# A change to a kernel

A Trainium2 kernel in raw Bass. Each change is traced through the code before it is run; then its result is given, and at the end why.

## The inputs

From the reference program:

~~~python
kernel_name = 'mk_macaron_d2_jaxref_r8_6fb5b3'
~~~

The reference program's inputs, by name, type and shape:

~~~text
L0_attn_x: float32 [1, 2048, 256]
L0_attn_w_q_a: float32 [256, 192]
L0_attn_q_a_ln: float32 [192]
L0_attn_w_q_b: float32 [192, 3072]
L0_attn_w_kv_a: float32 [256, 128]
L0_attn_kv_a_ln: float32 [64]
L0_attn_w_kv_b: float32 [64, 4096]
L0_attn_w_out: float32 [2048, 256]
L0_ffn_W_r: float32 [256, 1]
L0_ffn_b_r: float32 [1]
L0_ffn_W1: float32 [256, 1024]
L0_ffn_b1: float32 [1024]
L0_ffn_W2: float32 [1024, 256]
L0_ffn_b2: float32 [256]
L0_ffn_position_ids: int32 [4, 512]
L0_ffn_cache_position: int32 [512]
L1_attn_Wq: float32 [256, 256]
L1_attn_Wk: float32 [256, 256]
L1_attn_Wv: float32 [256, 256]
L1_attn_Wo: float32 [256, 256]
L1_ffn_factors: float32 [8, 256, 256]
L1_ffn_bias: float32 [256]
~~~

## The kernel

This version passes the check below. Parts that the changes do not touch are left out, as marked.

~~~python
import numpy as np
from contextlib import ExitStack
import concourse.bass as bass
from concourse import mybir
F32 = mybir.dt.float32
F32R = mybir.dt.float32r
BF16 = mybir.dt.bfloat16
ALU = mybir.AluOpType
ACT = mybir.ActivationFunctionType
AX = mybir.AxisListType
P = 128
TOKENS = 2048
DIM = 256
NT = TOKENS // P
ND = DIM // P
CH = 512
NCH = TOKENS // CH
TPC = CH // P
# ... lines 19 to 22 left out
QL, KL = 192, 64
DN, DR, DV = 128, 64, 128
DQ = DN + DR
# ... lines 26 to 28 left out
KT_PER_PAIR = sum(TPC * (j + 1) for j in range(NCH))
H1, D1 = 16, 16
SCALE1 = 1.0 / float(np.sqrt(DIM))
GROUP = 4
# ... lines 33 to 40 left out
    before = (row[:, None] < row[None, :]).astype(np.float32)
# ... lines 42 to 60 left out
class Core:
# ... lines 62 to 71 left out
        self.before = self.square[:, 1, :]
# ... lines 73 to 77 left out
    def sb(self, name, shape, dt, ctx=None):
        return (ctx or self.ctx).enter_context(self.nc.sbuf_tensor(name, shape, dt))
    def sem(self, name):
        s = self.nc.alloc_semaphore(name)
        self.step_semaphores.append(s)
# ... lines 83 to 120 left out
class Turn:
    def __init__(self, core, tag, source, target, banks, source_complete=False):
        self.core, self.source, self.target, self.banks = core, source, target, banks
        self.source_ready = None if source_complete else core.sem(f"{tag}_source_ready")
        self.turned = core.sem(f"{tag}_turned")
        self.evac_dve = core.sem(f"{tag}_evac_dve")
        self.evac_act = core.sem(f"{tag}_evac_act")
    def place(self, b):
        c, d = divmod(b, ND)
        return self.target[:, d, c * CH:(c + 1) * CH]
    def vector(self, dve):
        for b in range(0, 2 * NCH, 2):
            dve.wait_ge(self.turned, b + 1)
            self.core.nc.vector.tensor_copy(self.place(b), self.banks[b % len(self.banks)][:]).then_inc(self.evac_dve, 1)
    def scalar(self, act):
        for b in range(1, 2 * NCH, 2):
            act.wait_ge(self.turned, b + 1)
            self.core.nc.scalar.activation(self.place(b), self.banks[b % len(self.banks)][:], ACT.Copy).then_inc(self.evac_act, 1)
    def tensor(self, pe):
        nc, n = self.core.nc, len(self.banks)
        for b in range(2 * NCH):
# ... lines 142 to 149 left out
            last.then_inc(self.turned, 1)
# ... lines 151 to 164 left out
        self.turn = Turn(core, tag, xn, xn_t, banks)
# ... lines 166 to 193 left out
def routed_ffn_stage(core, tag):
    nc, inp, x = core.nc, core.inp, core.x
    with ExitStack() as ctx:
        def sb(name, shape, dt=F32):
            return core.sb(f"{tag}_{name}", shape, dt, ctx)
# ... lines 199 to 213 left out
        bank = [ctx.enter_context(nc.psum_tensor(f"{tag}_bank{i}", [P, CH], F32)) for i in range(8)]
# ... lines 215 to 219 left out
        with nc.Block() as block:
# ... lines 221 to 231 left out
            def _(dve):
# ... lines 233 to 279 left out
                for t in range(NT):
                    dve.wait_ge(s["scattered"], t // 2 + 1)
                    half = bank[(t // 2) % 2 * 4][:, (t % 2) * DIM:(t % 2 + 1) * DIM]
# ... lines 283 to 286 left out
            def _(act):
# ... lines 288 to 300 left out
                for c in range(1, NCH, 2):
                    act.wait_ge(s["onehot_turned"], c + 1)
                    nc.scalar.activation(onehot_t[:, TPC * c:TPC * (c + 1), :],
                                         bank[4 + c][:].rearrange("p (t q) -> p t q", q=P), ACT.Copy).then_inc(s["onehot_t_act"], 1)
            @block.tensor
            def _(pe):
                norm.tensor(pe)
                pe.wait_ge(s["wide_ready"], 1)
                for c in range(NCH):
                    norm.turn.wait_chunk(pe, c)
# ... lines 311 to 359 left out
def mixed_ffn_stage(core, tag, out=None):
    nc, x, inp = core.nc, core.x, core.inp
    with ExitStack() as ctx:
        first = not core.mixed_ready
# ... lines 364 to 367 left out
        bank = [ctx.enter_context(nc.psum_tensor(f"{tag}_bank{i}", [P, CH], F32)) for i in range(8)]
# ... lines 369 to 371 left out
        with nc.Block() as block:
# ... lines 373 to 405 left out
            def _(pe):
# ... lines 407 to 409 left out
                for b in range(NT // 2):
                    norm.turn.wait_chunk(pe, 2 * b // TPC)
# ... lines 412 to 432 left out
def wait(engine, sem, value):
    if not isinstance(value, int) or value > 0:
        engine.wait_ge(sem, value)
def latent_attention_stage(core):
    with ExitStack() as ctx:
        def sb(name, shape, dt=F32):
            return core.sb(f"lat_{name}", shape, dt, ctx)
# ... lines 440 to 444 left out
def latent_projections(core, qa_t, key_hi, key_lo, latent):
    nc, inp = core.nc, core.inp
    W = QL + KL + DR
    with ExitStack() as ctx:
        def sb(name, shape, dt=F32):
            return core.sb(f"latp_{name}", shape, dt, ctx)
# ... lines 451 to 458 left out
        bank = [ctx.enter_context(nc.psum_tensor(f"latp_bank{i}", [P, CH], F32)) for i in range(8)]
# ... lines 460 to 463 left out
        with nc.Block() as block:
# ... lines 465 to 472 left out
            def _(dve):
# ... lines 474 to 486 left out
                half = DR // 2
# ... lines 488 to 511 left out
            def _(act):
# ... lines 513 to 523 left out
                for c in range(NCH):
                    act.wait_ge(s["key_turned"], c + 1)
                    nc.scalar.activation(key_hi[:, c * CH:(c + 1) * CH], bank[c][:], ACT.Copy).then_inc(s["key_hi_done"], 1)
                for c in range(NCH):
                    act.wait_ge(s["q_turned"], c + 1)
                    nc.scalar.activation(qa_t[:, 0, c * CH:(c + 1) * CH], bank[4 + c][:], ACT.Copy).then_inc(s["q_copied"], 1)
                act.wait_ge(s["q_copied"], NCH)
            @block.tensor
            def _(pe):
                norm.tensor(pe)
                pe.wait_ge(s["loaded"], 80)
                for t in range(NT):
                    norm.turn.wait_chunk(pe, t // TPC)
# ... lines 537 to 559 left out
def key_tiles(j):
    return TPC * (j + 1)
STEPS_BEFORE = [sum(key_tiles(i) for i in range(j)) for j in range(NCH)]
def latent_schedule(first, last):
    events, side_uses = [], 0
# ... lines 565 to 568 left out
    for j in range(NCH):
        steps = key_tiles(j)
        slots = [[] for _ in range(steps)]
        main = []
# ... lines 573 to 577 left out
        for n, event in enumerate(main):
# ... lines 579 to 588 left out
        for n, event in enumerate(side):
# ... lines 590 to 592 left out
        for kt in range(steps):
            events.append(("scores", j, kt))
            events += slots[kt][:len(slots[kt]) // 2] if kt % 2 else slots[kt]
            if kt % 2:
                if kt > 1:
                    events.append(("values", j, kt // 2 - 1))
                elif not (first and j == 0):
                    events += [("values", j - 1, key_tiles((j - 1) % NCH) // 2 - 1), ("drain", j - 1)]
# ... lines 601 to 608 left out
LATENT_EPILOGUE = ([("values", -1, key_tiles(NCH - 1) // 2 - 1), ("drain", -1), ("sums", -1)]
                   + [("project", -1, i) for i in range(TPC)])
def latent_heads(core, qa_t, key_hi, key_lo, latent):
# ... lines 612 to 616 left out
    with ExitStack() as ctx:
        def sb(name, shape, dt=F32):
            return core.sb(f"lath_{name}", shape, dt, ctx)
# ... lines 620 to 627 left out
        query = sb("query", [P, CH])
        query_hi, query_lo = sb("query_hi", [P, NCH, 2, CH], F32R), sb("query_lo", [P, NCH, 2, CH], F32R)
        maxima = sb("maxima", [P, 2, TPC, NCH])
        row_max = sb("row_max", [P, 2, TPC])
        shift_diag = sb("shift_diag", [P, 2, TPC, P], F32R)
        shift = sb("shift", [P, 2, 2, CH])
# ... lines 634 to 640 left out
        out_bank = ctx.enter_context(nc.psum_tensor("lath_out", [P, CH], F32))
        sum_bank = ctx.enter_context(nc.psum_tensor("lath_sum", [P, CH], F32))
        end_bank = ctx.enter_context(nc.psum_tensor("lath_end", [P, CH], F32))
        side_bank = ctx.enter_context(nc.psum_tensor("lath_side", [P, CH], F32))
        names = ("tables_loaded q_kv_loaded out_loaded vector_constants"
# ... lines 646 to 649 left out
                 " drained end_done end_free inverse_ready first_added").split()
# ... lines 651 to 670 left out
        def side_use(pair, local, prologue):
            return local if prologue else pair * (NCH * 5) + PROLOGUE_SIDE + local
        with nc.Block() as block:
            @block.sync
            def _(sp):
# ... lines 676 to 680 left out
                with sp.Fori(1, PAIRS) as pair:
# ... lines 682 to 686 left out
                    sp.wait_ge(s["side_free"], side_use(pair - 1, 0, False) + 1)
# ... lines 688 to 690 left out
            def _(pe):
                def run(events, pair, prologue=False):
                    for kind, *a in events:
                        if kind == "scores":
                            j, kt = a
                            for h in range(2):
# ... lines 697 to 700 left out
                                diagonal = kt - TPC * j
                                q0 = max(diagonal, 0) * P
# ... lines 703 to 710 left out
                        elif kind == "values":
                            j, m = a
                            nj = j % NCH
                            steps = key_tiles(nj)
# ... lines 715 to 717 left out
                            for kt in (2 * m, 2 * m + 1):
                                q0 = max(kt - TPC * nj, 0) * P
                                for h in range(2):
                                    nc.tensor.matmul(out_bank[64 * h:64 * h + 64, q0:CH], latent[:, kt, 0:KL],
                                                     probs[:, 2 * (kt % 4) + h, q0:CH], start=(kt == 0), stop=(kt == steps - 1))
                            for kt in (2 * m, 2 * m + 1):
                                q0 = max(kt - TPC * nj, 0) * P
                                for h in range(2):
# ... lines 726 to 728 left out
                                    last = nc.tensor.matmul(sum_bank[row:row + 32, q0:CH], core.ones[:, 0:32],
                                                            probs[:, 2 * (kt % 4) + h, q0:CH],
                                                            start=(kt == 0 or (kt == 1 and nj > 0)), stop=(kt >= steps - 2))
                            last.then_inc(s["values_done"], 1)
                        elif kind == "maxima":
                            j, h, i, kc = a
                            nj = j % NCH
                            v = maxima_unit(pair, j, h, i, kc)
                            if i == 0 and kc == 0:
                                wait(pe, s["query_hi_done"], 2 * chunk(pair, j) + h + 1)
                            wait(pe, s["maxima_taken"], v - 1)
                            width = (i + 1) * P if kc == nj else CH
                            bank = max_bank[(i * (nj + 1) + kc) % 2]
                            mm = nc.tensor.matmul(bank[:, 0:width], query_hi[:, nj, h, i * P:(i + 1) * P],
                                                  key_hi[:, kc * CH:kc * CH + width], start=True, stop=(kc < nj))
                            if kc == nj:
                                mm = nc.tensor.matmul(bank[:, width - P:width], core.ident_b, core.mask_qk, start=False, stop=True)
                            mm.then_inc(s["maxima_done"], 1)
                        elif kind == "spread":
                            j, h, local = a
                            d = 2 * chunk(pair, j) + h
                            wait(pe, s["side_free"], side_use(pair, local, prologue))
                            wait(pe, s["diag_ready"], d + 1)
                            nc.tensor.matmul(side_bank[:], ones_r[:], shift_diag[:, h].rearrange("p t q -> p (t q)"),
                                             start=True, stop=True).then_inc(s["side_done"], 1)
                        elif kind == "query":
                            n, h, local = a
                            if h == 0:
                                wait(pe, s["rotation_weights_ready"], pair + n // NCH + 1)
                            wait(pe, s["side_free"], side_use(pair, local, prologue))
                            cols = slice((n % NCH) * CH, (n % NCH + 1) * CH)
                            for k in range(2):
                                mm = nc.tensor.matmul(side_bank[:], w_query[:, k, h, :], qa_t[:, k, cols], start=(k == 0), stop=(k == 1))
                            mm.then_inc(s["side_done"], 1)
                        elif kind == "turn_q_weights":
                            wait(pe, s["q_kv_loaded"], 48 * (pair + 1) if prologue else 48 * (pair + 2))
                            wait(pe, s["side_free"], side_use(pair, a[0], prologue))
                            for h in range(2):
                                nc.tensor.transpose(side_bank[:, h * QL:h * QL + P], raw_q[:, 0, h * DQ:h * DQ + DN], core.ident)
                                mm = nc.tensor.transpose(side_bank[:, h * QL + P:(h + 1) * QL], raw_q[0:QL - P, 1, h * DQ:h * DQ + DN],
                                                         core.ident[0:QL - P, 0:QL - P])
                            mm.then_inc(s["side_done"], 1)
                        elif kind == "turn_kv_weights":
                            wait(pe, s["side_free"], side_use(pair, a[0], prologue))
                            for n in range(4):
                                mm = nc.tensor.transpose(side_bank[:, n * P:(n + 1) * P], raw_kv[:, n * P:(n + 1) * P], core.ident)
                            mm.then_inc(s["side_done"], 1)
                        elif kind == "fold_query":
                            wait(pe, s["side_free"], side_use(pair, a[0], prologue))
                            for h in range(2):
                                nc.tensor.matmul(side_bank[:, h * P:h * P + KL], q_w_t[:, h, 0:P], kv_w_t[:, h, 0, :], start=True, stop=True)
                                mm = nc.tensor.matmul(side_bank[0:QL - P, h * P + KL:(h + 1) * P], q_w_t[:, h, P:QL], kv_w_t[:, h, 0, :],
                                                      start=True, stop=True)
                            mm.then_inc(s["side_done"], 1)
                        elif kind == "fold_out":
                            wait(pe, s["out_loaded"], 16 * (pair + 1))
                            wait(pe, s["side_free"], side_use(pair, a[0], prologue))
                            for h in range(2):
                                mm = nc.tensor.matmul(side_bank[64 * h:64 * h + 64, 0:DIM], kv_w_t[:, h, 1, :], raw_out[:, h, :],
                                                      start=True, stop=True)
                            mm.then_inc(s["side_done"], 1)
                        elif kind == "sums":
# ... lines 791 to 793 left out
                            for i in range(TPC):
                                mm = nc.tensor.transpose(end_bank[:, i * P:(i + 1) * P], sums_t[:, i * P:(i + 1) * P], core.ident)
                            mm.then_inc(s["end_done"], 1)
                        elif kind == "project":
# ... lines 798 to 800 left out
                            for h in range(2):
                                mm = nc.tensor.matmul(end_bank[:, h * DIM:(h + 1) * DIM], out_t[:, h, i * P:(i + 1) * P], w_value[:],
                                                      start=True, stop=True)
                            mm.then_inc(s["end_done"], 1)
# ... lines 805 to 807 left out
            def _(act):
                def copy_side(use, out, columns, rows=P):
                    wait(act, s["side_done"], use + 1)
                    return nc.scalar.activation(out, side_bank[0:rows, columns], ACT.Copy)
                def run(events, pair, prologue=False):
                    for kind, *a in events:
                        if kind == "scores":
                            j, kt = a
                            for h in range(2):
                                u = score_unit(pair, j, kt, h)
                                q0 = max(kt - TPC * j, 0) * P
                                wait(act, s["shift_added"], u + 1)
                                wait(act, s["values_done"], values_unit(pair, j, kt // 2) - 1)
                                nc.scalar.activation(probs[:, 2 * (kt % 4) + h, q0:CH], shifted[:, 2 * (kt % 2) + h, q0:CH], ACT.Exp,
                                                     scale=SCALE0).then_inc(s["exp_done"], 1)
                        elif kind == "drain":
                            n = chunk(pair, a[0])
                            wait(act, s["values_done"], values_unit(pair, a[0], key_tiles(a[0] % NCH) // 2 - 1) + 1)
                            for h in range(2):
                                rows = slice(64 * h, 64 * h + 64)
                                nc.scalar.activation(out_t[rows, h, :], out_bank[rows, :], ACT.Copy).then_inc(s["drained"], 1)
                            nc.scalar.activation(sums_t[:], sum_bank[:], ACT.Copy).then_inc(s["drained"], 1)
                        elif kind == "spread":
                            j, h, local = a
                            copy_side(side_use(pair, local, prologue), shift[:, j % 2, h, :], slice(0, CH)).then_inc(s["side_free"], 1)
                        elif kind == "query":
                            n, h, local = a
                            r = 2 * chunk(pair, n) + h
                            wait(act, s["query_lo_done"], r)
                            copy_side(side_use(pair, local, prologue), query[:], slice(0, CH)).then_inc(s["side_free"], 1)
                        elif kind == "split":
# ... lines 839 to 841 left out
                            nc.scalar.activation(query_hi[:, n % NCH, h, :], query[:], ACT.Copy).then_inc(s["query_hi_done"], 1)
                        elif kind == "turn_q_weights":
                            copy_side(side_use(pair, a[0], prologue), q_w_t[:].rearrange("p h r -> p (h r)"), slice(0, 2 * QL)).then_inc(s["side_free"], 1)
                            if prologue:
                                act.wait_ge(s["vector_constants"], 1)
                            for k, rows in enumerate((P, QL - P)):
                                rotated = raw_q[0:rows, k, :].rearrange("p (h c) -> p h c", h=2)[:, :, DN:DQ]
                                for odd in range(2):
                                    last = nc.scalar.activation(w_query[0:rows, k, :, KL + odd * DR // 2:KL + (odd + 1) * DR // 2],
                                                                rotated[:, :, odd:DR:2], ACT.Copy)
                            last.then_inc(s["rotation_weights_ready"], 1)
                        elif kind == "turn_kv_weights":
                            wait(act, s["side_done"], side_use(pair, a[0], prologue) + 1)
                            nc.scalar.activation(kv_w_t[:].rearrange("p h s r -> p (h s) r"),
                                                 side_bank[:].rearrange("p (n r) -> p n r", r=P)[:, :, 0:KL], ACT.Copy).then_inc(s["side_free"], 1)
                        elif kind == "fold_query":
                            use = side_use(pair, a[0], prologue)
                            wait(act, s["side_done"], use + 1)
                            folded = side_bank[:, 0:2 * P].rearrange("p (h k r) -> p h k r", h=2, k=2)
                            nc.scalar.activation(w_query[:, 0, :, 0:KL], folded[:, :, 0, :], ACT.Copy).then_inc(s["query_weights_ready"], 1)
                            nc.scalar.activation(w_query[0:QL - P, 1, :, 0:KL], folded[0:QL - P, :, 1, :], ACT.Copy).then_inc(s["side_free"], 1)
                        elif kind == "fold_out":
                            use = side_use(pair, a[0], prologue)
                            copy_side(use, w_value[:], slice(0, DIM)).then_inc(s["side_free"], 1)
                pairs(act, run)
            @block.gpsimd
            def _(pool):
                def run(events, pair, prologue=False):
                    for kind, *a in events:
                        if kind == "query":
                            n, h, local = a
                            r = 2 * chunk(pair, n) + h
                            if prologue and r == 0:
                                pool.wait_ge(s["tables_loaded"], 16)
                            pool.wait_ge(s["side_free"], side_use(pair, local, prologue) + 1)
                            nc.gpsimd.tensor_tensor(turn_a[64:P], query[64:P], rope[64:P, 0, (n % NCH) * CH:(n % NCH + 1) * CH],
# ... lines 878 to 880 left out
                            nc.gpsimd.tensor_tensor(query[64:P], turn_a[64:P], turn_b[64:P], ALU.add).then_inc(s["query_whole"], 1)
                        elif kind == "split":
# ... lines 883 to 885 left out
                            nc.gpsimd.tensor_tensor(query_lo[:, n % NCH, h, :], query[:], query_hi[:, n % NCH, h, :].bitcast(F32),
# ... lines 887 to 889 left out
            def _(dve):
                def run(events, pair, prologue=False):
                    for kind, *a in events:
                        if kind == "scores":
                            j, kt = a
                            for h in range(2):
                                u = score_unit(pair, j, kt, h)
                                q0 = max(kt - TPC * j, 0) * P
                                wait(dve, s["scores_done"], u + 1)
                                wait(dve, s["exp_done"], u - 3)
                                nc.vector.tensor_tensor(shifted[:, 2 * (kt % 2) + h, q0:CH], score_bank[h][:, q0:CH],
                                                        shift[:, j % 2, h, q0:CH], ALU.add).then_inc(s["shift_added"], 1)
                        elif kind == "maxima":
                            j, h, i, kc = a
                            nj = j % NCH
                            v = maxima_unit(pair, j, h, i, kc)
                            width = (i + 1) * P if kc == nj else CH
                            wait(dve, s["maxima_done"], v + 1)
                            nc.vector.reduce_max(maxima[:, h, i, kc:kc + 1], max_bank[(i * (nj + 1) + kc) % 2][:, 0:width],
                                                 AX.X).then_inc(s["maxima_taken"], 1)
                        elif kind == "shift":
# ... lines 911 to 914 left out
                            nc.vector.reduce_max(row_max[:, h, :], maxima[:, h, :, 0:nj + 1], AX.X).then_inc(s["row_max_done"], 1)
# ... lines 916 to 918 left out
                        elif kind == "spread":
                            wait(dve, s["side_free"], side_use(pair, a[2], prologue) + 1)
                        elif kind == "query":
                            n, h, local = a
                            r = 2 * chunk(pair, n) + h
                            cols = slice((n % NCH) * CH, (n % NCH + 1) * CH)
                            if prologue and r == 0:
                                dve.wait_ge(s["tables_loaded"], 16)
                            wait(dve, s["side_free"], side_use(pair, local, prologue) + 1)
                            wait(dve, s["query_whole"], r)
                            nc.vector.tensor_tensor(turn_b[64:96], query[96:P], rope[96:P, 1, cols], ALU.mult).then_inc(s["sine_done"], 1)
                            nc.vector.tensor_tensor(turn_b[96:P], query[64:96], rope[64:96, 1, cols], ALU.mult).then_inc(s["sine_done"], 1)
# ... lines 931 to 960 left out
        def sb(name, shape, dt=F32):
            return core.sb(f"att_{name}", shape, dt, ctx)
# ... lines 963 to 969 left out
def attention_projections(core, qk, v, w_o_t):
    nc, inp = core.nc, core.inp
    with ExitStack() as ctx:
        def sb(name, shape, dt=F32):
            return core.sb(f"attp_{name}", shape, dt, ctx)
# ... lines 975 to 979 left out
        bank = [ctx.enter_context(nc.psum_tensor(f"attp_bank{i}", [P, CH], F32)) for i in range(8)]
        norm = Norm(core, ctx, "attn", xn, xn_t, bank[:4])
        names = "weights_loaded rope_loaded weights_turned weights_copied qk_done v_done products_done rotated v_copied".split()
        s = {n: core.sem(f"attp_{n}") for n in names}
        with nc.Block() as block:
            @block.sync
            def _(sp):
                for m, name in enumerate(("Wq", "Wk", "Wv", "Wo")):
# ... lines 988 to 990 left out
            def _(dve):
# ... lines 992 to 994 left out
                for t in range(NT):
# ... lines 996 to 998 left out
                    scores = bank[4 + t % 2][:].rearrange("p (h c) -> p h c", c=D1)
                    for out, table in ((by_cos, 0), (by_sin, 1)):
                        last = nc.vector.tensor_tensor(out[:, t % 2, :].rearrange("p (h c) -> p h c", c=D1), scores,
# ... lines 1002 to 1012 left out
            def _(act):
                for m in range(4):
                    act.wait_ge(s["weights_turned"], m + 1)
                    to = w_o_t[:] if m == 3 else w_qkv_t[:, :, m * DIM:(m + 1) * DIM]
                    nc.scalar.activation(to, bank[4 + m][:].rearrange("p (k e) -> p k e", k=ND), ACT.Copy).then_inc(s["weights_copied"], 1)
                norm.scalar(act)
                for t in range(NT):
                    act.wait_ge(s["v_done"], t + 1)
                    nc.scalar.activation(v[:, t, :], bank[6 + t % 2][:, 0:DIM], ACT.Copy).then_inc(s["v_copied"], 1)
                act.wait_ge(s["v_copied"], NT)
            @block.tensor
            def _(pe):
# ... lines 1025 to 1029 left out
                                                       raw[:, m, e, k * P:(k + 1) * P], core.ident)
                    last.then_inc(s["weights_turned"], 1)
                norm.tensor(pe)
                pe.wait_ge(s["weights_copied"], 4)
                for t in range(NT):
                    norm.turn.wait_chunk(pe, t // TPC)
                    if t >= 2:
                        pe.wait_ge(s["products_done"], t - 1)
                    for k in range(ND):
                        last = nc.tensor.matmul(bank[4 + t % 2][:], xn_t[:, k, t * P:(t + 1) * P], w_qkv_t[:, k, 0:2 * DIM],
                                                start=(k == 0), stop=(k == ND - 1))
                    last.then_inc(s["qk_done"], 1)
                    if t >= 2:
                        pe.wait_ge(s["v_copied"], t - 1)
                    for k in range(ND):
                        last = nc.tensor.matmul(bank[6 + t % 2][:, 0:DIM], xn_t[:, k, t * P:(t + 1) * P], w_qkv_t[:, k, 2 * DIM:3 * DIM],
# ... lines 1046 to 1102 stand in the diff
        elif kind == "split":
            e = (*e, uses.get(("turn_shifted", j - 2, 1)))
        elif kind == "maxima":
            e = (*e, uses["turn_queries", j, rest[0] // 2])
        elif kind == "scores":
            e = (*e, uses["turn_shifted", j, rest[1] // 2])
        out.append(e)
# ... lines 1110 to 1116 stand in the diff
    final, side_end, _ = with_side_uses(attention_schedule(False, True), 0, uses)
    epilogue, _, _ = with_side_uses(ATTENTION_EPILOGUE, side_end - SIDE_PER_GROUP, {})
    with ExitStack() as ctx:
        def sb(name, shape, dt=F32):
            return core.sb(f"atth_{name}", shape, dt, ctx)
# ... lines 1122 to 1128 stand in the diff
        out_t = sb("out_t", [P, CH])
        inverse = sb("inverse", [P, TPC, GROUP])
        score_bank = [ctx.enter_context(nc.psum_tensor(f"atth_score{i}", [P, CH], F32)) for i in range(3)]
        max_bank = [ctx.enter_context(nc.psum_tensor(f"atth_max{i}", [P, CH], F32)) for i in range(3)]
        out_bank = ctx.enter_context(nc.psum_tensor("atth_out", [P, CH], F32))
        side_bank = ctx.enter_context(nc.psum_tensor("atth_side", [P, CH], F32))
        names = ("constants_ready zeroed q_high_done q_low_done q_copied k_high_done k_low_done k_copied v_copied"
                 " side_done side_free maxima_done maxima_taken row_max_done"
                 " shift_high_done shift_ready scores_done exp_done values_done drained inverse_ready").split()
        s = {n: core.sem(f"atth_{n}") for n in names}
        def groups(engine, run):
            run(prologue, 0)
            run(first, 0)
            with engine.Fori(1, NG - 1) as group:
                run(middle, group)
            run(final, NG - 1)
            run(epilogue, NG)
        def chunk(group, j):
            return group * NCH + j
        def side_use(group, local):
            return group * SIDE_PER_GROUP + SIDE_BEFORE + local
        def step_unit(group, j, kt):
            return group * KT_PER_PAIR + KT_PER_PAIR * (j // NCH) + STEPS_BEFORE[j % NCH] + kt
        def score_unit(group, j, kt, h):
# ... lines 1153 to 1161 stand in the diff
            start = (group + j // NCH) * (GROUP * D1) + base
            return slice(start, start + GROUP * D1) if isinstance(start, int) else bass.ds(start, GROUP * D1)
        def tiles(j):
            return slice(TPC * (j % NCH), TPC * (j % NCH) + TPC)
        def part(slot, j, n):
            return slot[:, j % 2, :, :, n * D1:(n + 1) * D1]
        def by_head(tensor, j, columns):
            return tensor[:, tiles(j), columns].rearrange("p t (h c) -> p t h c", c=D1)
        def rows_of(n):
            return slice(64 * n, 64 * n + 64)
        with nc.Block() as block:
            @block.vector
            def _(dve):
                nc.vector.memset(q_slot[:], 0.0).then_inc(s["constants_ready"], 1)
                nc.vector.memset(k_slot[:, :, :, :, 3 * D1:SLOT], 0.0)
                nc.vector.memset(v_one[:, :, :, D1:32], 0.0)
                for h in range(GROUP):
                    last = nc.vector.memset(query[rows_of(1 - h % 2), :, h, :].bitcast(F32), 0.0)
# ... lines 1180 to 1183 left out
                def run(events, group):
                    for kind, *a in events:
                        if kind == "split":
                            j, before = a
                            if before is not None:
                                wait(dve, s["side_done"], side_use(group, before) + 1)
                            nc.vector.memset(q_slot[:, j % 2, :, :, 3 * D1:3 * D1 + 2], 0.0).then_inc(s["zeroed"], 1)
                        elif kind == "maxima":
                            j, h, i, kc, turned = a
                            m = maxima_unit(group, j, h, i, kc)
                            nj = j % NCH
                            width = (i + 1) * P if kc == nj else CH
                            wait(dve, s["maxima_done"], m + 1)
                            nc.vector.reduce_max(maxima[:, h, i, kc:kc + 1], max_bank[maxima_place(j, h, i, kc) % 3][:, 0:width], AX.X)\
                              .then_inc(s["maxima_taken"], 1)
                        elif kind == "shift":
# ... lines 1200 to 1203 left out
                            nc.vector.reduce_max(row_max[:, heads, :], maxima[:, heads, :, 0:nj + 1], AX.X).then_inc(s["row_max_done"], 1)
# ... lines 1205 to 1209 left out
                        elif kind == "finish":
                            j, local = a
                            wait(dve, s["side_done"], side_use(group, local) + 1)
                            ended = side_bank[:].rearrange("p (t h c) -> p t h c", t=TPC, h=GROUP)
                            nc.vector.reciprocal(inverse[:], ended[:, :, :, D1]).then_inc(s["inverse_ready"], 1)
                            wait(dve, s["inverse_ready"], chunk(group, j) + 1)
                            nc.vector.tensor_tensor(by_head(attended, j, group_columns(group, j)), ended[:, :, :, 0:D1],
                                                    inverse[:].unsqueeze(3).broadcast_to([P, TPC, GROUP, D1]),
                                                    ALU.mult).then_inc(s["side_free"], 2)
                groups(dve, run)
            @block.gpsimd
            def _(pool):
                def run(events, group):
                    for kind, *a in events:
                        if kind == "split":
# ... lines 1225 to 1234 left out
            def _(act):
                act.wait_ge(s["constants_ready"], 3)
                def run(events, group):
                    for kind, *a in events:
                        if kind == "split":
                            j, before = a
                            if before is not None:
                                wait(act, s["side_done"], side_use(group, before) + 1)
                            n = chunk(group, j)
                            nc.scalar.activation(part(q_slot, j, 0).bitcast(F32R), by_head(qk, j, group_columns(group, j)), ACT.Copy)\
                              .then_inc(s["q_high_done"], 1)
                            nc.scalar.activation(part(k_slot, j, 0).bitcast(F32R), by_head(qk, j, group_columns(group, j, DIM)), ACT.Copy)\
                              .then_inc(s["k_high_done"], 1)
                            wait(act, s["q_high_done"], n + 1)
                            nc.scalar.activation(part(q_slot, j, 1), part(q_slot, j, 0), ACT.Copy).then_inc(s["q_copied"], 1)
                            wait(act, s["k_high_done"], n + 1)
                            nc.scalar.activation(part(k_slot, j, 2), part(k_slot, j, 0), ACT.Copy).then_inc(s["k_copied"], 1)
                        elif kind == "split_values":
                            j, = a
                            if j >= NCH or not isinstance(group, int) or group > 0:
# ... lines 1255 to 1269 stand in the diff
                            q0 = max(kt - TPC * j, 0) * P
                            wait(act, s["scores_done"], score_unit(group, j, kt, h) + 1)
                            wait(act, s["values_done"], step_unit(group, j, kt) - 3)
                            nc.scalar.activation(probs[:, kt % 4, h, q0:CH], score_bank[score_place(j, kt, h) % 3][:, q0:CH], ACT.Exp,
                                                 scale=SCALE1).then_inc(s["exp_done"], 1)
                        elif kind == "drain":
                            j, = a
                            wait(act, s["values_done"], step_unit(group, j, key_tiles(j % NCH) - 1) + 1)
                            nc.scalar.activation(out_t[:], out_bank[:], ACT.Copy).then_inc(s["drained"], 1)
                groups(act, run)
            @block.tensor
            def _(pe):
                def turn(slot, j, pair):
                    for i in range(TPC):
                        last = nc.tensor.transpose(side_bank[:, i * P:(i + 1) * P], slot[:, j % 2, i, 2 * pair:2 * pair + 2, :]
                                                   .rearrange("p h c -> p (h c)"), core.ident)
                    last.then_inc(s["side_done"], 1)
                def run(events, group):
                    for kind, *a in events:
                        if kind.startswith("turn") or kind == "finish":
                            wait(pe, s["side_free"], side_use(group, a[-1]) * 2)
                        if kind == "turn_keys":
                            j, pair, local = a
                            wait(pe, s["k_low_done"], chunk(group, j) + 1)
                            wait(pe, s["k_copied"], chunk(group, j) + 1)
                            turn(k_slot, j, pair)
                        elif kind == "turn_queries":
                            j, pair, local = a
                            wait(pe, s["q_low_done"], chunk(group, j) + 1)
                            wait(pe, s["q_copied"], chunk(group, j) + 1)
                            wait(pe, s["zeroed"], chunk(group, j) + 1)
                            turn(q_slot, j, pair)
                        elif kind == "turn_shifted":
                            j, pair, local = a
                            wait(pe, s["shift_ready"], 2 * chunk(group, j) + pair + 1)
                            turn(q_slot, j, pair)
                        elif kind == "maxima":
                            j, h, i, kc, turned = a
                            m = maxima_unit(group, j, h, i, kc)
                            nj = j % NCH
                            if h % 2 == 0 and i == 0 and kc == 0:
                                wait(pe, s["side_free"], 2 * (side_use(group, turned) + 1))
# ... lines 1312 to 1318 stand in the diff
                            mm.then_inc(s["maxima_done"], 1)
                        elif kind == "scores":
                            j, kt, h, turned = a
                            u = score_unit(group, j, kt, h)
                            if kt == 0:
                                wait(pe, s["side_free"], 2 * (side_use(group, turned) + 1))
                            wait(pe, s["exp_done"], u - 2 if score_place(j, kt, h) else u)
                            diagonal = kt - TPC * j
# ... lines 1327 to 1333 stand in the diff
                        elif kind == "values":
                            j, kt, half = a
                            nj = j % NCH
                            q0 = max(kt - TPC * nj, 0) * P
                            wait(pe, s["exp_done"], score_unit(group, j, kt, 2 * half + 1) + 1)
                            if kt % TPC == 0 and kt // TPC == nj and half == 0:
                                wait(pe, s["v_copied"], chunk(group, j) + 1)
                            if kt == 0 and half == 0:
                                wait(pe, s["drained"], chunk(group, j))
                            for h in (2 * half, 2 * half + 1):
                                mm = nc.tensor.matmul(out_bank[32 * h:32 * h + 32, q0:CH], v_one[:, kt, h, :],
                                                      probs[:, kt % 4, h, q0:CH],
                                                      start=(kt == 0), stop=(kt == key_tiles(nj) - 1))
                            if half:
                                mm.then_inc(s["values_done"], 1)
                        elif kind == "finish":
                            j, local = a
                            wait(pe, s["drained"], chunk(group, j) + 1)
                            for i in range(TPC):
                                last = nc.tensor.transpose(side_bank[:, i * P:(i + 1) * P], out_t[:, i * P:(i + 1) * P], core.ident)
                            last.then_inc(s["side_done"], 1)
# ... lines 1355 to 1357 left out
def attention_output(core, attended, w_o_t):
    nc, x = core.nc, core.x
    with ExitStack() as ctx:
        attended_t = core.sb("atto_attended_t", [P, ND, TOKENS], F32, ctx)
        bank = [ctx.enter_context(nc.psum_tensor(f"atto_bank{i}", [P, CH], F32)) for i in range(8)]
        turn = Turn(core, "atto", attended, attended_t, bank[:4], source_complete=True)
        projected, added = core.sem("atto_projected"), core.sem("atto_added")
        with nc.Block() as block:
            @block.vector
            def _(dve):
                turn.vector(dve)
# ... lines 1369 to 1374 left out
            def _(act):
                turn.scalar(act)
            @block.tensor
            def _(pe):
                turn.tensor(pe)
                for b in range(NT // 2):
                    turn.wait_chunk(pe, 2 * b // TPC)
# ... lines 1382 to 1415 left out
~~~

## The check

Each version is built for the chip and then run in the instruction-level simulator with its race detector on. The run must end, and the outputs must be finite and agree with the reference within bounds. A version can fail by a data race, a semaphore race, a deadlock, NaN or inf, wrong values, a read of memory that it has not written, or a refusal by the build. The simulator fills memory that was never written with NaN and refuses most reads of bytes that still belong to an earlier tile. The race detector takes semaphore waits and drains, with what follows from them, as order. Queue order serves between TensorE's matmuls and transposes, except in the row-tile case below; on another engine it does not order a compute instruction's write after an earlier compute instruction's read, whatever the distance. It also counts as data races, when nothing orders them, two engines on one PSUM bank and 32-partition quadrant, reads included; two matmuls from different row tiles of one tiling mode into one bank and quadrant; and two Pool instructions in which different Q7 cores both read or both write the same 16 partitions, the cores being counted from each operand's start partition. A wait on an engine's compute instruction covers its earlier compute instructions. Most reads of SBUF or PSUM bytes last written under another tensor's name are refused, padding included.

## Change 1, to the kernel above

~~~diff
--- before.py
+++ after.py
@@ -1046,57 +1046,79 @@
                                                 start=(k == 0), stop=(k == ND - 1))
                     last.then_inc(s["v_done"], 1)
     core.end_step()
+LAG = 3
+FINISH_AT = LAG
+MAXIMA_STEPS = [(-11.0, -8.9), (-7.0, -0.6), (0.5, 8.6), (9.8, 22.8)]
+def preparation(j):
+    start, end = MAXIMA_STEPS[j]
+    units = [[("maxima", j, h, i, kc) for i in range(TPC) for kc in range(j + 1)] for h in range(GROUP)]
+    main = units[0] + units[1] + [("shift", j, 0)] + units[2] + units[3] + [("shift", j, 1)]
+    each = (end - start) / len(main)
+    out = [(start - 3, ("split", j)), (start + 2.2, ("split_values", j))]
+    out += [(start + n * each, event) for n, event in enumerate(main)]
+    def turn(step, kind, pair):
+        halves = 1 if kind == "turn_keys" else 2
+        return [[(step, (kind, j, pair))] + [(step + 0.24 * (n + 1), ("place", kind, j, pair, n)) for n in range(halves)]]
+    middle = (start + end) / 2
+    turns = turn(start - 1, "turn_keys", 0) + turn(start - 0.6, "turn_queries", 0)
+    turns += turn(start + 0.2 * (middle - start), "turn_keys", 1) + turn(start + 0.5 * (middle - start), "turn_queries", 1)
+    turns += turn(middle + 0.4, "turn_shifted", 0) + turn(end + 0.2, "turn_shifted", 1)
+    return out, turns
+def placed_events():
+    placed = []
+    for j in range(NCH):
+        alone, turns = preparation(j)
+        placed += [(step, j, [(step, event)]) for step, event in alone] + [(turn[0][0], j, turn) for turn in turns]
+    placed += [(STEPS_BEFORE[j + 1] + FINISH_AT, j, [(STEPS_BEFORE[j + 1] + FINISH_AT, ("finish", j))]) for j in range(-1, NCH - 1)]
+    placed.sort(key=lambda p: p[0])
+    out, side_end = [], -KT_PER_PAIR
+    for step, j, together in placed:
+        if together[0][1][0].startswith("turn") or together[0][1][0] == "finish":
+            late = max(side_end - step, 0)
+            side_end = together[-1][0] + late + 0.01
+            together = [(at + late, event) for at, event in together]
+        out.append((step, j, together))
+    return out
+def in_chunk(event, j, to):
+    at = event.index(j, 1)
+    return (*event[:at], to, *event[at + 1:])
 def attention_schedule(first, last):
+    placed = []
+    for step, j, together in placed_events():
+        if step >= 0 and not (first and j < 0):
+            placed += together
+        elif step < 0 and not last:
+            placed += [(at + KT_PER_PAIR, in_chunk(event, j, j + NCH)) for at, event in together]
+    placed.sort(key=lambda e: e[0])
     events = []
     for j in range(NCH):
-        steps = key_tiles(j)
-        slots = [[] for _ in range(steps)]
-        if not (last and j == NCH - 1):
-            n = j + 1
-            units = [[("maxima", n, h, i, kc) for i in range(TPC) for kc in range(n % NCH + 1)] for h in range(GROUP)]
-            main = units[0] + units[1] + [("shift", n, 0)] + units[2] + [("turn_shifted", n, 0)] + units[3] + [("shift", n, 1)]
-            turns = [(kind, n, pair) for pair in range(2) for kind in ("turn_keys", "turn_queries")]
-            start = 5 if j == NCH - 1 else 0
-            gap = 1 if j == 0 else 2
-            if j == 0:
-                slots[0] += turns[0:2]
-                slots[1] += turns[2:4]
-            else:
-                for i, turn in enumerate(turns):
-                    slots[start + i] .append(turn)
-            first_slot = start + gap if j else 0
-            for i, event in enumerate(main):
-                slots[first_slot + i * (steps - first_slot) // len(main)].append(event)
-            slots[max(start, steps // 2)].append(("split_values", n))
-            if not (last and j == NCH - 2):
-                slots[-2].append(("split", n + 1))
-        if not (first and j == 0):
-            slots[2].append(("finish", j - 1))
-        for kt in range(steps):
+        for kt in range(key_tiles(j)):
             follow = (j, kt - LAG) if kt >= LAG else (j - 1, key_tiles((j - 1) % NCH) - LAG + kt)
-            values = [] if first and j == 0 and kt < LAG else [[("values", *follow, half)] for half in range(2)]
-            if values and kt == LAG - 1:
-                values[1].append(("drain", j - 1))
-            scores = [[("scores", j, kt, h)] for h in range(GROUP)]
-            atoms = scores[0:2] + values[0:1] + scores[2:4] + values[1:2]
+            atoms = [[("scores", j, kt, h)] for h in range(GROUP)]
+            if not (first and j == 0 and kt < LAG):
+                for half in range(2):
+                    atoms[2 * half + 1].append(("values", *follow, half))
+                if kt == LAG - 1:
+                    atoms[3].append(("drain", j - 1))
             for n, atom in enumerate(atoms):
-                events += atom + slots[kt][n * len(slots[kt]) // len(atoms):(n + 1) * len(slots[kt]) // len(atoms)]
-        if not (last and j == NCH - 1):
-            events.append(("turn_shifted", j + 1, 1))
-    return events
-LAG = 2
-ATTENTION_PROLOGUE = ([("split", 0), ("split_values", 0), ("split", 1)]
-                      + [(kind, 0, pair) for pair in range(2) for kind in ("turn_keys", "turn_queries")]
-                      + [("maxima", 0, h, i, 0) for h in range(GROUP) for i in range(TPC)]
-                      + [("shift", 0, 0), ("shift", 0, 1), ("turn_shifted", 0, 0), ("turn_shifted", 0, 1)])
-ATTENTION_EPILOGUE = ([("values", -1, key_tiles(NCH - 1) - LAG + i, half) for i in range(LAG) for half in range(2)] + [("drain", -1), ("finish", -1)])
+                events += atom
+                while placed and placed[0][0] < STEPS_BEFORE[j] + kt + (n + 1) / len(atoms):
+                    events.append(placed.pop(0)[1])
+    return events + [event for _, event in placed]
+def attention_prologue():
+    placed = [e for step, _, together in placed_events() if step < 0 for e in together]
+    return [event for _, event in sorted(placed, key=lambda e: e[0])]
+ATTENTION_EPILOGUE = ([("values", -1, key_tiles(NCH - 1) - LAG + i, half) for i in range(LAG) for half in range(2)]
+                      + [("drain", -1), ("finish", -1)])
 SIDE_PER_GROUP = 7 * NCH
-SIDE_BEFORE = 5
+SIDE_BEFORE = sum(e[0].startswith("turn") for e in attention_prologue()) - 1
 def with_side_uses(events, start, earlier):
     out, uses = [], dict(earlier)
     for e in events:
         kind, j, *rest = e
-        if kind.startswith("turn") or kind == "finish":
+        if kind == "place":
+            e = (*e, uses[e[1:4]])
+        elif kind.startswith("turn") or kind == "finish":
             if kind != "finish":
                 uses[kind, j, rest[0]] = start
             e, start = (*e, start), start + 1
@@ -1110,7 +1132,7 @@
     return out, start, uses
 def attention_heads(core, qk, v, attended):
     nc = core.nc
-    prologue, _, uses = with_side_uses(ATTENTION_PROLOGUE, -SIDE_BEFORE, {})
+    prologue, _, uses = with_side_uses(attention_prologue(), -SIDE_BEFORE, {})
     first, _, uses = with_side_uses(attention_schedule(True, False), 1, uses)
     uses = {(kind, j - NCH, pair): use - SIDE_PER_GROUP for (kind, j, pair), use in uses.items()}
     middle, _, _ = with_side_uses(attention_schedule(False, False), 0, uses)
@@ -1122,7 +1144,7 @@
         q_slot, k_slot = sb("q_slot", [P, 2, TPC, GROUP, SLOT]), sb("k_slot", [P, 2, TPC, GROUP, SLOT])
         v_one = sb("v_one", [P, NT, GROUP, 32])
         key = sb("key", [P, 2, TOKENS], F32R)
-        query = sb("query", [P, 2, GROUP, CH], F32R)
+        query = sb("query", [P, NCH, GROUP, CH], F32R)
         maxima = sb("maxima", [P, GROUP, TPC, NCH])
         row_max = sb("row_max", [P, GROUP, TPC])
         probs = sb("probs", [P, 4, GROUP, CH])
@@ -1153,9 +1175,8 @@
             return step_unit(group, j, kt) * GROUP + h
         def maxima_unit(group, j, h, i, kc):
             return step_unit(group, j, 0) * GROUP + (h * TPC + i) * (j % NCH + 1) + kc
-        UNITS = GROUP * KT_PER_PAIR
         def maxima_place(j, h, i, kc):
-            return (GROUP * (STEPS_BEFORE[j % NCH] + KT_PER_PAIR * (j // NCH) - STEPS_BEFORE[1]) + (h * TPC + i) * (j % NCH + 1) + kc) % UNITS
+            return GROUP * STEPS_BEFORE[j % NCH] + (h * TPC + i) * (j % NCH + 1) + kc
         def score_place(j, kt, h):
             return GROUP * (STEPS_BEFORE[j] + kt) + h
         def group_columns(group, j, base=0):
@@ -1255,15 +1276,14 @@
                                 wait(act, s["values_done"], step_unit(group, j - j % NCH - 1, TPC * (j % NCH) + TPC - 1) + 1)
                             nc.scalar.activation(v_one[:, tiles(j), :, 0:D1], by_head(v, j, group_columns(group, j)), ACT.Copy)\
                               .then_inc(s["v_copied"], 1)
-                        elif kind == "turn_keys":
-                            j, pair, local = a
+                        elif kind == "place":
+                            turned, j, pair, n, local = a
                             wait(act, s["side_done"], side_use(group, local) + 1)
-                            nc.scalar.activation(key[:, pair, (j % NCH) * CH:(j % NCH + 1) * CH], side_bank[:], ACT.Copy).then_inc(s["side_free"], 2)
-                        elif kind in ("turn_queries", "turn_shifted"):
-                            j, pair, local = a
-                            wait(act, s["side_done"], side_use(group, local) + 1)
-                            for n in range(2):
-                                nc.scalar.activation(query[rows_of(n), j % 2, 2 * pair + n, :], side_bank[rows_of(n), :],
+                            if turned == "turn_keys":
+                                nc.scalar.activation(key[:, pair, (j % NCH) * CH:(j % NCH + 1) * CH], side_bank[:],
+                                                     ACT.Copy).then_inc(s["side_free"], 2)
+                            else:
+                                nc.scalar.activation(query[rows_of(n), j % NCH, 2 * pair + n, :], side_bank[rows_of(n), :],
                                                      ACT.Copy).then_inc(s["side_free"], 1)
                         elif kind == "scores":
                             j, kt, h, turned = a
@@ -1312,7 +1332,7 @@
                             wait(pe, s["maxima_taken"], m - 2 if maxima_place(j, h, i, kc) else m)
                             width = (i + 1) * P if kc == nj else CH
                             bank = max_bank[maxima_place(j, h, i, kc) % 3]
-                            mm = nc.tensor.matmul(bank[:, 0:width], query[:, j % 2, h, i * P:(i + 1) * P],
+                            mm = nc.tensor.matmul(bank[:, 0:width], query[:, j % NCH, h, i * P:(i + 1) * P],
                                                   key[:, h // 2, kc * CH:kc * CH + width], start=True, stop=(kc < nj))
                             if kc == nj:
                                 mm = nc.tensor.matmul(bank[:, width - P:width], core.ident_b, core.mask_qk, start=False, stop=True)
@@ -1327,7 +1347,7 @@
                             q0 = max(diagonal, 0) * P
                             bank = score_bank[score_place(j, kt, h) % 3]
                             mm = nc.tensor.matmul(bank[:, q0:CH], key[:, h // 2, kt * P:(kt + 1) * P],
-                                                  query[:, j % 2, h, q0:CH], start=True, stop=(diagonal < 0))
+                                                  query[:, j % NCH, h, q0:CH], start=True, stop=(diagonal < 0))
                             if diagonal >= 0:
                                 mm = nc.tensor.matmul(bank[:, q0:q0 + P], core.ident_b, core.mask_kq, start=False, stop=True)
                             mm.then_inc(s["scores_done"], 1)
~~~

### Trace

1. Hunks in order.
 - Hunk 1 replaces the hand-made slots with step-placed events. LAG goes 2 to 3. New `placed_events`, `in_chunk`, `attention_prologue` and `place` events appear. SIDE_BEFORE is computed from the prologue.
 - Hunk 2 makes the prologue a call.
 - Hunk 3 grows `query` from [P, 2, 4, 512] to [P, 4, 4, 512].
 - Hunk 4 drops UNITS and makes `maxima_place` per group (max_bank, mod 3).
 - Hunk 5 moves the ACT evacuation of side_bank from the turn events to `place`, with the same `side_free` increments.
 - Hunks 6 and 7 index `query` by `j % NCH` on PE.

2. Side counts. STEPS_BEFORE = [0, 4, 12, 24] and KT_PER_PAIR = 40. Turns with a negative step are all 6 of chunk 0, all 6 of chunk 1, and two of chunk 2 (`turn_keys` 0 at -0.5, `turn_queries` 0 at -0.1).
 - That gives 14 turns, so SIDE_BEFORE = 13 and the prologue's locals run -13..0, which `side_use` maps to 0..13.
 - The first group drops finish(-1) and uses locals 1..27. A middle group uses 0..27, which is 28 = SIDE_PER_GROUP.
 - In a middle group finish(-1) at step 3 has local 2, after `turn_keys` (2,1) at 1.31 and `turn_queries` (2,1) at 2.525. From local 3 on, first and middle agree, so the inherited `uses` hold in every loop trip.
 - The final group uses 28 - 14 = 14, and the epilogue continues at -14 under group NG. The numbering closes.

3. LAG = 3 against four probs slots. Exp of step t waits `step_unit(...) - 3`, so values of step t-4, issued at step t-1: earlier in the list. The drain at kt = 2 follows the last values of chunk j-1. Values (j, 0) comes at kt = 3, after it. Finish at S+3 is popped only after step S+3's first atom, since 3 < 3 is false, so the drain precedes it. No cycle arises here.

4. Does a rewritten `key` overlap scores still reading it? Chunk 4's `turn_keys` is at 28 and its place at 28.24, writing columns 0..511. Chunk 3 reads kt 0..3 at steps 24..27, and ACT has waited `scores_done` for those before the place. Chunk 5's place is at 32.24, after kt 4..7 at steps 28..31. Chunk 6's is at about 39.74, after steps 32..35. This is ordered.

5. `v_one`: split_values(4) at 31.2 needs values (3, 3), which is issued at step 30. split_values(5) at 35.2 needs (3, 7), issued at step 34. The wait on `values_done` refers to an earlier event each time.

6. `query` slots: the memset on `query[rows_of(1 - h % 2), :, h, :]` covers all four slots, so the unwritten half is zero. Slot 0 is rewritten near 28.6, long after scores of chunk 0 at steps 0..3, which ACT has waited for. The growth is 16 KiB per partition; the other allocations are partly left out, so no total can be formed.

7. `maxima_place`: 160 units per group, and 160 mod 3 = 1, so the rotation breaks at place 0. There the wait is `m`, all units taken. At place 1 the wait m-2 covers places up to 158 of the previous group, and that bank's last use was 157. It closes.

8. Now the positions of `place` against the events that need it. PE's maxima with h even, i = 0, kc = 0 run `wait(pe, s["side_free"], 2 * (side_use(group, turned) + 1))`, which needs both halves of `turn_queries` placed. ACT must meet those places before any wait on later PE work. Is that true for each chunk?
 - Chunk 0: `turn_queries` 0 at -11.6, places -11.36 and -11.12, maxima from -11. Pair 1: turn at -10.475, places -10.235 and -9.995, and maxima h = 2 at -9.95. Both hold.
 - Chunk 1: places -7.36 and -7.12, maxima from -7. Holds.
 - Chunk 2: `turn_keys` (2,0) at -0.5 pushes `turn_shifted` (1,1) to -0.25 and `turn_queries` (2,0) to 0.24, with places 0.48 and 0.72, past the maxima at 0.5. All of them have step < 0, though, so they sit whole in the prologue or at the tail of the previous group, before that maxima.

9. Chunk 3: start 9.8, end 22.8. Side work near it:
 - `turn_shifted` (2,1) has step 8.6 + 0.2 = 8.8, and `turn_keys` (3,0) has step 9.8 - 1 = 8.8. Before them finish(0) at 7 leaves side_end 7.01.
 - If shifted goes first: places 9.04 and 9.28, side_end 9.29; keys late 0.49, place 9.53, side_end 9.54. If keys go first: place 9.04, side_end 9.05; shifted late 0.25, places 9.29 and 9.53, side_end 9.54. The tie does not matter.
 - `turn_queries` (3,0) has step 9.2, so late = 0.34: the turn is at 9.54, place n = 0 at 9.78, place n = 1 at 10.02.
 - `late` shifts only the side group. `("maxima", 3, 0, 0, 0)` stays at 9.8.

10. List order from there. Step 9 is j = 1, kt = 5. After its last atom the pop takes everything below 10.0: place n = 0 (9.78), maxima (3,0,0,0) at 9.8, and the next maxima at 9.997. Then `("scores", 1, 6, 0)` is emitted. Only then, with bound 10.25, comes place n = 1 at 10.02.
 - PE stops at maxima (3,0,0,0), waiting for `side_free` to count both places of `turn_queries` (3,0).
 - ACT does place n = 0, skips maxima, and reaches scores (1,6,0): `wait(act, s["scores_done"], score_unit(group, j, kt, h) + 1)`, in group 0 unit 40, so 41.
 - The 41st `scores_done` comes from PE's scores (1,6,0), behind the blocked maxima in PE's stream. ACT's place n = 1 is behind its blocked exp.
 - Could another increment supply the missing count? `side_free` moves only by places and by finish on DVE. Finish(1) is at 15, later, and its transposes are behind the same PE wait. Nothing else releases it.

11. Does the build stop earlier on a missing key? `turn_queries` (3,0) at 9.54 precedes the maxima at 9.8, so `uses["turn_queries", j, rest[0] // 2]` exists. Each place follows its turn. The `place` tuple `e[1:4]` is (kind, j, pair), as stored.

12. Weighing: the numbering, slot reuse and bank rotation hold on the printed lines. The step 10 cycle between PE and ACT is met in the first group on every schedule, because both streams are in order. Space and the left-out lines remain a small doubt. The forecast is a hang in group 0, at step 10 of the attention heads.

Verdict before the run: it deadlocks (chance of passing: 4 in 100).

### Result

The version deadlocked.

~~~text
DeadlockException: Deadlock detected!
simulate(): machine quiescent with 23 timeline(s) still parked — deadlock:
  core 0 I-10507: parked on SemWait { wait: SyncWait { sync_type: semaphore, id: 102, ant_name: Some("atth_q_high_done"), wait_mode: sem_ge_imm, wait_value: Some(5), wait_reg: None }, receive_overhead_ns: 35 }
  core 0 I-10810: parked on SemWait { wait: SyncWait { sync_type: semaphore, id: 116, ant_name: Some("atth_scores_done"), wait_mode: sem_ge_imm, wait_value: Some(41), wait_reg: None }, receive_overhead_ns: 4 }
  core 0 I-13575: parked on SemWait { wait: SyncWait { sync_type: semaphore, id: 110, ant_name: Some("atth_side_free"), wait_mode: sem_ge_imm, wait_value: Some(42), wait_reg: None }, receive_overhead_ns: 12 }
  core 0 I-17776: parked on SemWait { wait: SyncWait { sync_type: semaphore, id: 97, ant_name: Some("barrier_Pool_Activation_PE_DVE_SP_release"), wait_mode: sem_ge_imm, wait_value: Some(1), wait_reg: None }, receive_overhead_ns: 0 }
  core 0 I-9126: parked on SemWait { wait: SyncWait { sync_type: semaphore, id: 111, ant_name: Some("atth_maxima_done"), wait_mode: sem_ge_imm, wait_value: Some(97), wait_reg: None }, receive_overhead_ns: 7 }
[cut]
~~~

## Trying a fix

Steps 9 and 10 found it. PE's `atth_side_free` 42 is 2 * (20 + 1), use 20 being `turn_queries` (3,0); ACT's `atth_scores_done` 41 blocks the last place, and DVE's `atth_maxima_done` 97 is the same maxima. The `9.8` start must leave room for both places.

~~~diff
--- before.py
+++ after.py
@@ -1049,5 +1049,5 @@
 LAG = 3
 FINISH_AT = LAG
-MAXIMA_STEPS = [(-11.0, -8.9), (-7.0, -0.6), (0.5, 8.6), (9.8, 22.8)]
+MAXIMA_STEPS = [(-11.0, -8.9), (-7.0, -0.6), (0.5, 8.6), (10.2, 22.8)]
 def preparation(j):
     start, end = MAXIMA_STEPS[j]
~~~

With start 10.2, `turn_keys` (3,0) goes to 9.29 and ends at 9.54; `turn_queries` (3,0) keeps 9.6, with places 9.84 and 10.08, before the first maxima. Pair 1's query places end at 13.83, before its maxima near 16.5, and `turn_shifted` (3,1) still ends before step 24. Side counts stay the same and no space is added. The build already got past allocation; a race in left-out lines, hidden by the early hang, is the remaining risk. Chance of passing: 88 in 100.

The patched version passed the check.

The run confirms that a start of 10.2 cures the fault in the simulator; the patched version was not run on a chip. It adds no wait. It gives up 0.4 of a step: chunk 3's maxima begin later and are packed into 12.6 steps, not 13. `placed_events` still delays turns without delaying maxima, so the other starts in `MAXIMA_STEPS` rest on their own margins, chunk 2's on the split at step 0.

## Why change 1 failed

The rule comes from the code: each engine runs its list in order, so a `place` must not follow scores that PE issues behind the maxima needing that place. Before the change ACT evacuated both halves inside the one `turn_queries` event, so no scores could come between them. A chip would hang too: the waits are real, and the Trainium skill's page on PSUM calls ScalarE's queue strict FIFO.

The trace in hindsight. Step 10 decided it, on the delays worked out in step 9: it named the 41st `scores_done` and the blocked maxima before the run. Step 6 left the space total open because allocations were left out; the build reached the simulator, so this version fits. Step 12's small doubt about left-out lines is settled by the parked waits. Reuse of `key`, `v_one` and `query` in later groups was not reached in the failing version, but the patched version keeps those lines and ran clean.

To carry over. When a schedule delays some events to serialise a shared bank, recompute the delayed times and check in the merged list that no producer stands, on its own engine, behind a wait that needs work queued behind its consumer. Putting each producer before its consumer is enough for that pair, but a producer may follow its consumer where no such wait comes between them.
